# A change to a kernel

A Trainium2 kernel in raw Bass. Each change is traced through the code before it is run; then its result is given, and at the end why.

## The inputs

From the reference program:

~~~python
kernel_name = 'mk_gnn_resnorm_d2_gnn_r8_a79f28'
~~~

The reference program's inputs, by name, type and shape:

~~~text
x: float32 [12500, 64]
src: int32 [200000]
dst: int32 [200000]
edge_attr_16: float32 [200000, 16]
edge_attr_32: float32 [200000, 32]
L0_gnn_W_node: float32 [64, 64]
L0_gnn_W_edge: float32 [16, 4]
L0_gnn_attn_src: float32 [4, 16]
L0_gnn_attn_dst: float32 [4, 16]
L0_gnn_ln_gamma: float32 [64]
L0_gnn_ln_beta: float32 [64]
L1_gnn_W1: float32 [160, 128]
L1_gnn_b1: float32 [128]
L1_gnn_W2: float32 [128, 64]
L1_gnn_b2: float32 [64]
L1_gnn_Wn: float32 [64, 64]
L1_gnn_bn: float32 [64]
~~~

## The kernel

This version passes the check below. Parts that the changes do not touch are left out, as marked.

~~~python
from contextlib import ExitStack
import concourse.bass as bass
from concourse import mybir
F32 = mybir.dt.float32
BF16 = mybir.dt.bfloat16
I32 = mybir.dt.int32
ALU = mybir.AluOpType
ACT = mybir.ActivationFunctionType
AX = mybir.AxisListType
P = 128
N, E = 12500, 200000
D, H, HD = 64, 4, 16
F16, F32E = 16, 32
HID = 128
RECV = HID + D
SLOPE, EPS_SOFTMAX, EPS_LN = 0.2, 1e-8, 1e-5
LANE = 1568
NE = P * LANE
NB = 100
NP = P * NB
NC = 10
QUADS = [(0, 4), (4, 8), (8, NC)]
NPC = NC // 2
NK = NB // NC
REAL_Q = N // NB
ROW = D + 2 * H
ZCOL, MCOL = D, D + H
C0 = 32
K0 = LANE // C0
RING0 = 4
G0E = P // F16
C1 = 8
K1 = LANE // C1
RING1 = 4
BANK = 512
LOW = BANK - 1
HIGH = LANE - LOW
G1E = P // F32E
WEIGHT_DMAS_0, WEIGHT_DMAS_1 = 3, 9
XPARTS = 5
SPREAD = 5
TABS = 4
ZERO_COLS = 2048
NOWHERE = 1 << 20
def build(nc, x, xT2, src, dst, e16g, e32g, W_node2, W_nodeT2, attn2, W_edge_bd, W1e_bd, W1n, gamma, beta,
          b1, W2, b2, bn, out):
    table0 = nc.dram_tensor("table0", (NP, ROW), F32).ap()
    dst_term = nc.dram_tensor("dst_term", (NE, H), F32).ap()
    rows0 = nc.dram_tensor("rows0", (NE, ROW), F32).ap()
    table1s = nc.dram_tensor("table1s", (NP, HID), F32).ap()
    table1d = nc.dram_tensor("table1d", (NP, HID), F32).ap()
    recv_term = nc.dram_tensor("recv_term", (NE, HID), F32).ap()
    rows1 = nc.dram_tensor("rows1", (NE, HID), F32).ap()
# ... lines 54 to 59 left out
    rows1_p = rows1.rearrange("(p t) c -> p t c", t=LANE)
    recv_p = recv_term.rearrange("(p t) c -> p t c", t=LANE)
    x_q = x.rearrange("(q b) c -> q b c", b=NB)
    out_q = out.rearrange("(q b) c -> q b c", b=NB)
    with ExitStack() as ctx:
        ctx.enter_context(nc.allow_non_contiguous_dma(reason="one column of the small tables: a few elements"))
        def sb(name, shape, dt=F32):
            return ctx.enter_context(nc.sbuf_tensor(name, shape, dt))
        def sem(name):
            return ctx.enter_context(nc.semaphore(name))
        ps = ctx.enter_context(nc.psum_tensor("ps", [P, 8, 512], F32))
        src_idx = sb("src_idx", [P, LANE], I32)
        same = sb("same", [P, LANE])
# ... lines 73 to 80 left out
        same_segT = sb("same_segT", [P, P])
# ... lines 82 to 86 left out
        w1e_bd = sb("w1e_bd", [P, G1E * HID])
# ... lines 88 to 122 left out
        edge_arena = sb("edge_arena", [P, (RING0 + 2) * C0 * ROW])
        edge_terms = [sb(f"edge_terms{r}", [P, 4, P]) for r in range(4)]
        def part(arena, at, *shape):
            size = 1
            for s in shape:
                size *= s
            flat = arena[:, at:at + size]
            if len(shape) == 1:
                return flat
            if len(shape) == 2:
                return flat.rearrange("p (a b) -> p a b", b=shape[1])
            return flat.rearrange("p (a b c) -> p a b c", b=shape[1], c=shape[2])
        G0 = [part(edge_arena, s * C0 * ROW, C0, ROW) for s in range(RING0)]
        R0 = [part(edge_arena, (RING0 + r) * C0 * ROW, C0, ROW) for r in range(2)]
        W1R = C1 * HID
        G1 = [part(edge_arena, s * W1R, C1, HID) for s in range(RING1)]
        X1 = [part(edge_arena, (RING1 + s) * W1R, C1, HID) for s in range(RING1)]
        H1 = [part(edge_arena, (2 * RING1 + s) * W1R, C1, HID) for s in range(RING1)]
        score = sb("score", [P, C0, H])
        expo = sb("expo", [P, C0, 2 * H])
        wq = sb("wq", [P, C0, 2 * H])
        node_arena = sb("node_arena", [P, 13120])
        dst_i = part(node_arena, 0, LANE).bitcast(I32)
        LW = LANE + 2
# ... lines 147 to 173 left out
        var = part(node_arena, 11706, NC)
        rstd = part(node_arena, 11716, NC)
        big_a = part(node_arena, 4160, H, P)
        big_b = part(node_arena, 4672, H, P)
        big_c = part(node_arena, 5184, H, P)
        mc = part(node_arena, 5696, H)
        RG1 = [part(node_arena, r * NC * HID, NC, HID) for r in range(2)]
        rgT = [part(node_arena, 6560 + j * 4 * P, 4 * P) for j in range(len(QUADS))]
        b2_part = part(node_arena, 0, NB, D)
        fin = [part(node_arena, 2560 + r * NC * D, NC, D) for r in range(2)]
        PAIRS = NB // 2
        weights_in, weights1_in = sem("weights_in"), sem("weights1_in")
        xT_in = [sem(f"xT_in{i}") for i in range(XPARTS)]
# ... lines 187 to 219 left out
        start_ix_ready = sem("start_ix_ready")
        pss_stored, pds_stored, pds_scattered = [sem("pss_st0"), sem("pss_st1")], [sem("pds_st0"), sem("pds_st1")], [sem("pds_sc0"), sem("pds_sc1")]
        lane_recv_in = sem("lane_recv_in")
        lead_in = sem("lead_in")
        ix1_ready = sem("ix1_ready")
        gathered1 = [sem(f"gathered1_{s}") for s in range(RING1)]
        recv_in = [sem(f"recv_in{s}") for s in range(RING1)]
        e32_in = [sem(f"e32_in{s}") for s in range(RING1)]
        edge1_mm, pre_ready, relu_done = sem("edge1_mm"), sem("pre_ready"), sem("relu_done")
        dv1, rows1_ready, recv_used = sem("dv1"), sem("rows1_ready"), sem("recv_used")
        rows1_stored = [sem(f"rows1_stored{s}") for s in range(RING1)]
        carry1_mm, carry1_cp = sem("carry1_mm"), sem("carry1_cp")
        rg1_in, rg1_used, end1_ix_ready = [sem("rg1_in0"), sem("rg1_in1")], sem("rg1_used"), sem("end1_ix_ready")
        sel1_ready, rgT_mm, rgT_ready, agg_mm, agg_used = sem("sel1_ready"), sem("rgT_mm"), sem("rgT_ready"), sem("agg_mm"), sem("agg_used")
        dvf, var1_ready, std1_ready, fin_ready = sem("dvf"), sem("var1_ready"), sem("std1_ready"), sem("fin_ready")
        fin_stored = [sem("fin_stored0"), sem("fin_stored1")]
        block = ctx.enter_context(nc.Block())
        TABG = [min(3, PAIRS - 3 * g) for g in range((PAIRS + 2) // 3)]
        COLS = [(c, min(BANK, LANE + 1 - c)) for c in range(0, LANE + 1, BANK)]
        @block.sync
        def _(sp):
# ... lines 241 to 266 left out
            for c in range(2):
                sp.dma_start(edge_terms[c][:, :, :], e16g[:, 4 * c:4 * c + 4, :]).then_inc(e16_in[c], 16)
            sp.wait_ge(upto_ready, 1)
            sp.dma_start(upto[1:P, 0:1], upto[0:P - 1, NB:NB + 1]).then_inc(wraps_in, 16)
            sp.wait_ge(terms_scattered, 16 * NB)
            sp.dma_start(node_wide[:, 0:LANE * H], dst_term_p).then_inc(terms_in, 16)
            def chunk0(c, slot, it):
                par = slot % 2
                for z in range(2):
                    sp.dma_start(recv_flat[:, bass.ds(c * (2 * ZERO_COLS) + z * ZERO_COLS, ZERO_COLS)],
                                 zeros[:, :]).then_inc(recv_zeroed, 16)
                sp.wait_ge(edge_mm, c + 1)
                if not (isinstance(c, int) and c + 2 >= K0):
                    sp.dma_start(edge_terms[par][:, :, :], e16g[:, bass.ds(c * 4 + 8, 4), :]).then_inc(e16_in[par], 16)
                sp.wait_ge(rows0_ready, c + 2)
                sp.dma_start(rows0_p[:, bass.ds(c * C0, C0), :], R0[par]).then_inc(rows0_stored[par], 16)
# ... lines 283 to 292 left out
            def tables(k, r):
                sp.wait_ge(pss_out, k * NPC + (NPC + 2))
                sp.dma_start(table1s_q[:, bass.ds(k * NC, NC), :], PSs[r]).then_inc(pss_stored[r], 16)
                sp.wait_ge(pds_out, k * NPC + (NPC + 2))
                sp.dma_start(table1d_q[:, bass.ds(k * NC, NC), :], PDs[r]).then_inc(pds_stored[r], 16)
            def node_rows(k, r):
                sp.wait_ge(node0_used, k + 1)
                sp.dma_start(xc[r], x_q[:, bass.ds(k * NC + 2 * NC, NC), :]).then_inc(xh_in[r], 16)
                sp.dma_start(hc[r], table0_q[:, bass.ds(k * NC + 2 * NC, NC), :]).then_inc(xh_in[r], 16)
            node_rows(0, 0)
            with sp.Fori(0, NK // 2 - 2) as it:
                for r in range(2):
                    node_rows(it * 2 + (r + 1), 1 - r)
                    tables(it * 2 + r, r)
            node_rows(NK - 3, 1)
            for k in range(NK - 4, NK):
                tables(k, k % 2)
            for s in range(RING1):
                sp.dma_start(edge_terms[s][:, 0:2, :], e32g[:, 2 * s:2 * s + 2, :]).then_inc(e32_in[s], 16)
            for r in range(2):
                sp.wait_ge(pds_scattered[r], 16 * (NB // 2 + 1))
            for s in range(RING1 - 1):
                sp.dma_start(X1[s], recv_p[:, s * C1:s * C1 + C1, :]).then_inc(recv_in[s], 16)
            sp.wait_ge(recv_used, 1)
            sp.dma_start(X1[3], recv_p[:, 3 * C1:4 * C1, :]).then_inc(recv_in[3], 16)
            def chunk1(c, s, loads):
                if loads:
                    sp.wait_ge(edge1_mm, c + 1)
                    sp.dma_start(edge_terms[s][:, 0:2, :], e32g[:, bass.ds(c * 2 + 2 * RING1, 2), :]).then_inc(e32_in[s], 16)
                    sp.wait_ge(recv_used, c + 2)
                    sp.dma_start(X1[s], recv_p[:, bass.ds(c * C1 + RING1 * C1, C1), :]).then_inc(recv_in[s], 16)
                sp.wait_ge(rows1_ready, c + 2)
                sp.dma_start(rows1_p[:, bass.ds(c * C1, C1), :], H1[s]).then_inc(rows1_stored[s], 16)
            with sp.Fori(0, K1 // RING1 - 1) as it:
                for s in range(RING1):
                    chunk1(it * RING1 + s, s, True)
            for c in range(K1 - RING1, K1):
                chunk1(c, c % RING1, False)
            def store_out(k, r):
                sp.wait_ge(fin_ready, k + 1)
                sp.dma_start(out_q[:, bass.ds(k * NC, NC), :], fin[r][0:REAL_Q]).then_inc(fin_stored[r], 16)
            with sp.Fori(0, NK // 2) as it:
                for r in range(2):
                    store_out(it * 2 + r, r)
# ... lines 337 to 344 left out
        def _(pool):
# ... lines 346 to 369 left out
            def gather0(slot):
                for u in range(C0):
                    pool.indirect_dma_start(G0[slot][:, u, :], None, table0,
                                            bass.IndirectOffsetOnAxis(ap=ix[slot][:, u:u + 1], axis=0)).then_inc(gathered0[slot], 16)
# ... lines 374 to 378 left out
            def gather_columns(lo, hi):
                for t in range(lo, hi):
                    slot, u = divmod(t, C0)
                    if u == 0:
                        pool.wait_ge(ix0_ready, slot + 1)
                    pool.indirect_dma_start(G0[slot][:, u, :], None, table0,
                                            bass.IndirectOffsetOnAxis(ap=ix[slot][:, u:u + 1], axis=0)).then_inc(gathered0[slot], 16)
            def scatter_terms(lo, hi):
                for b in range(lo, hi):
                    pool.indirect_dma_start(dst_term, bass.IndirectOffsetOnAxis(ap=start_idx[:, b:b + 1], axis=0),
                                            a_dst[:, b, :], None, bounds_check=NE - 1, oob_is_err=False).then_inc(terms_scattered, 16)
            gather_columns(0, C0)
            pool.wait_ge(terms_zeroed, 64)
# ... lines 392 to 411 left out
            def gather_last(r, rows, RG, done):
                for b in range(NC):
                    pool.indirect_dma_start(RG[r][:, b, :], None, rows,
                                            bass.IndirectOffsetOnAxis(ap=end_ix[r][:, b:b + 1], axis=0)).then_inc(done[r], 16)
            def scatter_first(r):
                for b in range(NC):
                    pool.indirect_dma_start(recv_term, bass.IndirectOffsetOnAxis(ap=start_ix[r][:, b:b + 1], axis=0),
                                            PDs[r][:, b, :], None, bounds_check=NE - 1, oob_is_err=False).then_inc(pds_scattered[r], 16)
            for par in range(2):
                pool.wait_ge(rows0_stored[par], 16 * (1 + K0 // 2 + (1 - par)))
# ... lines 422 to 444 left out
            for k in range(NK - 4, NK):
                pool.wait_ge(pds_out, k * NPC + NPC + 2)
                pool.wait_ge(start_ix_ready, k + 1)
                scatter_first(k % 2)
            def gather1(slot):
                for u in range(C1):
                    pool.indirect_dma_start(G1[slot][:, u, :], None, table1s,
                                            bass.IndirectOffsetOnAxis(ap=ix[slot][:, u:u + 1], axis=0)).then_inc(gathered1[slot], 16)
            for r in range(2):
                pool.wait_ge(pss_stored[r], 16 * (NK // 2 + 1))
                pool.wait_ge(pds_stored[r], 16 * (NK // 2 + 1))
            pool.indirect_dma_start(X1[3][:, C1 - 1, :], None, table1d,
                                    bass.IndirectOffsetOnAxis(ap=ends_i[:, 0:1], axis=0)).then_inc(lane_recv_in, 16)
            for slot in range(RING1):
                pool.wait_ge(ix1_ready, slot + 1)
                gather1(slot)
            pool.reg_mov(gather_turn, RING1 + 1)
            pool.reg_mov(free_turn, 1)
            with pool.Fori(0, K1 // RING1 - 1) as it:
                for slot in range(RING1):
                    pool.wait_ge(nodes_ready, 1)
                    pool.wait_ge(ix1_ready, gather_turn)
                    pool.wait_ge(relu_done, free_turn)
                    pool.reg_add(gather_turn, gather_turn, 1)
                    pool.reg_add(free_turn, free_turn, 1)
                    gather1(slot)
            for s in range(RING1):
                pool.wait_ge(rows1_stored[s], 16 * (K1 // RING1 + 1))
            for r in range(2):
                pool.wait_ge(end1_ix_ready, r + 1)
                gather_last(r, rows1, RG1, rg1_in)
            pool.reg_mov(gather_turn, 3)
            with pool.Fori(0, NK // 2 - 1) as it:
                for r in range(2):
                    pool.wait_ge(nodes_ready, 1)
# ... lines 480 to 483 left out
        def _(pe):
            def mm(out_, lhsT, rhs, start=True, stop=True):
                return pe.matmul(out_, lhsT, rhs, start=start, stop=stop)
            pe.wait_ge(weights_in, 16 * WEIGHT_DMAS_0)
            mm(ps[:, 7, 0:2 * H], wnT2[:, :], acat[:, :]).then_inc(fused_mm, 1)
            pe.wait_ge(fused_in, 1)
            for g, m in enumerate(TABG):
# ... lines 491 to 511 left out
            pe.wait_ge(seg_mm, 1)
            mm(ps[:, 7, 128:256], ones[:, :], below[:, 0, :]).then_inc(fused_mm, 1)
            pe.wait_ge(seg_mm, 2)
            pe.transpose(ps[:, 7, 256:384], same_seg[:, :], ident[:, :]).then_inc(fused_mm, 1)
            def scores(c, par, it2):
                pe.wait_ge(e16_in[par], it2 * 16 + 16)
                pe.wait_ge(edge_mm_free, c + 1)
                for g in range(4):
                    last = mm(ps[:, par, 32 * g:32 * g + 32], edge_terms[par][:, g, :], we_bd[:, :])
                last.then_inc(edge_mm, 1)
# ... lines 522 to 540 left out
            def carry(k):
                pe.wait_ge(sel_ready, k + 1)
                pe.wait_ge(cc_ready, k + 1)
                for b in range(NC):
                    last = mm(ps[:, b // 5, (b % 5) * ROW:(b % 5 + 1) * ROW], carry_sel[:, b, :], carry0[:, :])
                last.then_inc(carried, 1)
            def project(k, r, next_carry):
                def turned(g):
                    pe.transpose(ps[:, 2 + (r + g) % 2, 0:P], x1c[r][:, 2 * g:2 * g + 2, :].rearrange("p a b -> p (a b)"),
                                 ident[:, :]).then_inc(x1T_mm, 1)
                pe.wait_ge(x1_ready, k + 1)
                turned(0)
                for g in range(NPC):
                    turn = (r + g) % 2
                    if g + 1 < NPC:
                        turned(g + 1)
                    pe.wait_ge(x1T_ready, k * NPC + (g + 1))
                    pe.wait_ge(pss_out, k * NPC + (g + 1))
                    for j in range(2):
                        last = mm(ps[:, 4 + turn, j * HID:(j + 1) * HID], x1T[turn], w1n[:, j, 0:HID])
                    last.then_inc(send_mm, 1)
                    pe.wait_ge(pds_out, k * NPC + (g + 1))
                    for j in range(2):
                        o = ps[:, 6 + turn, j * RECV:(j + 1) * RECV]
                        mm(o, x1T[turn], w1n[:, j, HID:HID + RECV], True, False)
                        last = mm(o, ones3[:, :], bias_parts[:, :], False, True)
                    last.then_inc(recv_mm, 1)
                    if g == 2 and next_carry:
                        carry(k + 2)
# ... lines 570 to 572 left out
            carry(1)
            with pe.Fori(0, NK // 2 - 1) as it:
                for r in range(2):
                    project(it * 2 + r, r, True)
            for k in (NK - 2, NK - 1):
                project(k, k % 2, False)
            pe.wait_ge(pss_out, NB // 2 + 2)
            pe.wait_ge(pds_out, NB // 2 + 2)
            def edge1(c, s, it):
                pe.wait_ge(e32_in[s], it * 16 + 16)
                pe.wait_ge(pre_ready, c + 1)
                for g in range(2):
                    last = mm(ps[:, 2 * s + g, :], edge_terms[s][:, g, :], w1e_bd[:, :])
                last.then_inc(edge1_mm, 1)
            with pe.Fori(0, K1 // RING1) as it:
                for s in range(RING1):
                    edge1(it * RING1 + s, s, it)
            pe.wait_ge(rows1_ready, K1 + 1)
            pe.wait_ge(pre_ready, K1 + RING1)
            mm(ps[:, 0, 0:P], H1[(K1 - 1) % RING1][:, C1 - 1, :], same_segT[:, :]).then_inc(carry1_mm, 1)
            pe.wait_ge(carry1_cp, 1)
            mm(ps[:, 1, 0:D], rgT[0][:, 0:P], w2[:, :]).then_inc(carry1_mm, 1)
            pe.wait_ge(carry1_cp, 2)
            def node1(k, r, it):
                pe.wait_ge(rg1_in[r], it * (16 * NC) + 16 * NC)
                pe.wait_ge(rgT_ready, k * len(QUADS) + len(QUADS))
# ... lines 599 to 615 left out
        def _(act):
            def ix_copy(slot, cols, width, ready):
                act.activation(ix[slot][:, 0:width], src_idx[:, cols], ACT.Copy).then_inc(ready, 1)
            for s in range(2):
                act.sem_inc(row_free[s], 1)
# ... lines 621 to 627 left out
            with act.Fori(0, NB // 2) as j:
                for i in range(2):
                    act.wait_ge(row_ready[i], j + 1)
                    act.activation(junk_a[i][:, 0:HIGH], rows[i][:, BANK:LANE + 1], ACT.Sign, bias=node_half[:, bass.ds(j * 2 + i, 1)],
                                   scale=-1.0, accum_out=sign_sum[:, bass.ds(j * 2 + i, 1)]).then_inc(row_free[i], 1)
            def turn0(c, slot, copies):
                act.wait_ge(expo_ready, c + 1)
                act.activation(wq[:, :, :], expo[:, :, :], ACT.Exp).then_inc(wq_ready, 1)
                if copies:
                    ix_copy(slot, bass.ds(c * C0 + RING0 * C0, C0), C0, ix0_ready)
# ... lines 638 to 645 left out
            act.activation(big_c, big_b, ACT.Exp).then_inc(carry_exp, 1)
            def root(turn, variance, std):
                act.wait_ge(variance, turn + 1)
                act.activation(rstd, var, ACT.Sqrt, bias=eps[:, 0:1], scale=1.0 / D).then_inc(std, 1)
            def carries_out(k):
                act.wait_ge(carried, k + 1)
                act.wait_ge(cc_free, k + 1)
                act.activation(cc.rearrange("p (a b) c -> p a (b c)", a=2), ps[:, 0:2, 0:5 * ROW], ACT.Copy).then_inc(cc_ready, 1)
            def project(k, r, pairs):
                def transposed(g):
                    turn = (r + g) % 2
                    act.wait_ge(x1T_mm, k * NPC + (g + 1 + NPC))
                    act.activation(x1T[turn], ps[:, 2 + turn, 0:P], ACT.Copy).then_inc(x1T_ready, 1)
                for g in pairs:
                    turn = (r + g) % 2
                    pair = slice(2 * g, 2 * g + 2)
                    if g == 0:
                        transposed(0)
                    if g + 1 < NPC:
                        transposed(g + 1)
                    act.wait_ge(send_mm, k * NPC + (g + 1))
                    act.activation(PSs[r][:, pair, :].rearrange("p b f -> p (b f)"), ps[:, 4 + turn, 0:2 * HID],
                                   ACT.Copy).then_inc(pss_out, 1)
                    bank = ps[:, 6 + turn, 0:2 * RECV].rearrange("p (b f) -> p b f", f=RECV)
                    act.wait_ge(recv_mm, k * NPC + (g + 1))
                    act.activation(PDs[r][:, pair, :], bank[:, :, 0:HID], ACT.Copy)
                    act.activation(node_wide[:, bass.ds(k * (NC * D) + 2 * g * D, 2 * D)].rearrange("p (b f) -> p b f", f=D),
                                   bank[:, :, HID:RECV], ACT.Copy).then_inc(pds_out, 1)
            def slots(k, r, it):
                act.wait_ge(pss_stored[r], it * 16 + 16)
                act.wait_ge(pds_stored[r], it * 16 + 16)
                act.wait_ge(pds_scattered[r], it * (16 * NC) + 16)
                act.reg_add(spare, spare, 1)
                act.activation(start_ix[r][:, :], start_idx[:, bass.ds(k * NC, NC)], ACT.Copy).then_inc(start_ix_ready, 1)
            def turn(k, r, it, last=False):
                act.wait_ge(e8_ready, k + 1)
                act.activation(f8, e8, ACT.Exp).then_inc(f8_ready, 1)
                if r is not None:
                    slots(k - 1, r, it)
                    project(k - 1, r, (0, 1, 2))
                root(k * 2, var_ready, std_ready)
                if not last:
                    carries_out(k + 1)
                if r is not None:
                    project(k - 1, r, (3, 4))
                root(k * 2 + 1, var_ready, std_ready)
            spare = act.alloc_register("spare")
            act.reg_mov(spare, 0)
            carries_out(0)
            turn(0, None, None)
            with act.Fori(0, NK // 2 - 1) as it:
                for r in range(2):
                    turn(it * 2 + (r + 1), r, it)
            turn(NK - 1, 0, NK // 2 - 1, last=True)
            slots(NK - 1, 1, NK // 2 - 1)
            project(NK - 1, 1, range(NPC))
            def turn1(c, s, it, copies):
                act.wait_ge(rows1_stored[s], it * 16 + 16)
                act.wait_ge(pre_ready, c + (1 + RING1))
                act.activation(H1[s], G1[s], ACT.Relu).then_inc(relu_done, 1)
                if copies:
                    ix_copy(s, bass.ds(c * C1 + RING1 * C1, C1), C1, ix1_ready)
            with act.Fori(0, K1 // RING1 - 1) as it:
                for s in range(RING1):
                    turn1(it * RING1 + s, s, it, True)
            for c in range(K1 - RING1, K1):
                turn1(c, c % RING1, c // RING1, False)
            def turned(k, r):
                for n, (lo, hi) in enumerate(QUADS):
                    act.wait_ge(rgT_mm, k * len(QUADS) + (n + 1))
                    act.activation(rgT[n][:, 0:(hi - lo) * P], ps[:, 4 + n, 0:(hi - lo) * P], ACT.Copy).then_inc(rgT_ready, 1)
                act.activation(end_ix[r][:, :], end_idx[:, bass.ds(k * NC + 2 * NC, NC)], ACT.Copy).then_inc(end1_ix_ready, 1)
            act.wait_ge(carry1_cp, 2)
            turned(0, 0)
            with act.Fori(0, NK // 2 - 1) as it:
                for r in range(2):
                    turned(it * 2 + (r + 1), 1 - r)
# ... lines 723 to 727 left out
        def _(dve):
            done = [0]
            def link(ins):
                done[0] += 1
                ins.then_inc(dv, 1)
                dve.wait_ge(dv, done[0])
            tt, ts, stt, scan = dve.tensor_tensor, dve.tensor_scalar, dve.scalar_tensor_tensor, dve.tensor_tensor_scan
            for s in range(2):
                dve.sem_inc(row_free[s], 1)
            dve.sem_inc(edge_mm_free, 2)
            dve.sem_inc(pds_out, 2)
            dve.sem_inc(cc_free, 1)
            dve.sem_inc(pre_ready, RING1)
            dve.sem_inc(agg_used, 2)
            dve.sem_inc(x1T_mm, NPC)
            dve.sem_inc(rgT_ready, len(QUADS))
            dve.memset(end_idx[:, NB:NB + 2 * NC], 0)
            dve.memset(R0[1][:, C0 - 1, :], 0.0).then_inc(rows0_ready, 1)
            dve.wait_ge(fused_mm, 1)
# ... lines 747 to 773 left out
            def not_before(k):
                return ts(below[:, :, :], iota_q[:, :, :], lows[:, k], None, ALU.is_ge)
            def lanes_hot(k, r):
                stt(onehot[r], iota_q[:, :, :], nexts[:, k], below[:, :, :], ALU.is_lt, ALU.mult).then_inc(onehot_ready, 1)
            link(not_before(slice(0, 1)))
            lanes_hot(slice(0, 1), 0)
            rows = [ps[:, 4 * i, :] for i in range(2)]
            STEPSC = 6
# ... lines 782 to 784 left out
                    def step(ins):
                        n[0] += 1
                        ins.then_inc(dvc, 1)
                        dve.wait_ge(dvc, it * (2 * STEPSC) + (r * STEPSC + n[0]))
# ... lines 789 to 832 left out
            link(tt(same[:, 0:1], ends[:, 0:1], ends[:, 2:3], ALU.is_equal))
            ts(below[:, 0, :], ident[:, :], ends[:, 3:4], None, ALU.mult).then_inc(seg_mm, 1)
            dve.wait_ge(fused_mm, 2)
            stt(same_seg[:, :], ps[:, 7, 128:256], ends[:, 0:1], earlier[:, :], ALU.is_equal, ALU.mult).then_inc(seg_mm, 1)
            dve.wait_ge(fused_mm, 3)
            dve.tensor_copy(same_segT[:, :], ps[:, 7, 256:384]).then_inc(seg_mm, 1)
            dve.wait_ge(weights1_in, 16 * WEIGHT_DMAS_1)
            for j in range(2):
# ... lines 841 to 851 left out
            link(tt(bias_rest[:, :], bias_rest[:, :], mid, ALU.subtract))
            stt(bias_parts[:, :], bias_rest[:, :], mine[2], bias_sum[:, :], ALU.mult, ALU.add).then_inc(own_term, 1)
            terms = node_wide[:, 0:LANE * H].rearrange("p (t h) -> p t h", h=H)
            dve.wait_ge(terms_in, 16)
# ... lines 856 to 860 left out
            def wide(ap, shape):
                return ap.to_broadcast(shape)
            def turn0(c, slot, it):
# ... lines 864 to 866 left out
                M = R[:, :, MCOL:ROW]
# ... lines 868 to 872 left out
                dve.wait_ge(edge_mm_free, c + 3)
                stt(score[:, :, :], score[:, :, :], SLOPE, score[:, :, :], ALU.mult, ALU.max).then_inc(dv0, 1)
                dve.wait_ge(dv0, c * 4 + 2)
                dve.wait_ge(rows0_stored[par], it * 32 + (16 * (slot // 2) + 16))
# ... lines 877 to 885 left out
                feats = G[:, :, 0:D].rearrange("p t (h d) -> p t h d", d=HD)
                tt(feats, feats, wide(wq[:, :, 0:H].unsqueeze(3), [P, C0, H, HD]), ALU.mult).then_inc(dv0, 1)
                dve.wait_ge(dv0, c * 4 + 4)
                dve.wait_ge(rows0_ready, c + 1)
# ... lines 890 to 906 left out
            link(dve.tensor_reduce(mc, big_a, AX.X, ALU.max))
            tt(big_b, big_a, wide(mc.unsqueeze(2), [P, H, P]), ALU.subtract).then_inc(carry_exp, 1)
            dve.wait_ge(carry_exp, 2)
            tt(big_c, big_c, seg4, ALU.mult).then_inc(carry_ready, 1)
# ... lines 911 to 915 left out
            def choose(k, ready):
                ts(carry_sel[:, :, :], iota_q[:, :, :], firsts[:, bass.ds(k, 1)], None, ALU.is_equal).then_inc(ready, 1)
            def norm(chain, turn, variance, std):
                chain(dve.tensor_reduce(mu, ya, AX.X, ALU.add))
                chain(ts(mu, mu, 1.0 / D, None, ALU.mult))
                chain(tt(ya, ya, wide(mu.unsqueeze(2), [P, NC, D]), ALU.subtract))
                chain(tt(sq, ya, ya, ALU.mult))
                dve.tensor_reduce(var, sq, AX.X, ALU.add).then_inc(variance, 1)
                dve.wait_ge(std, turn + 1)
                chain(dve.reciprocal(rstd, rstd))
            def chained(sem_, start, steps):
                n = [0]
                def chain(ins):
                    n[0] += 1
                    ins.then_inc(sem_, 1)
                    dve.wait_ge(sem_, start + n[0])
                def end():
                    assert n[0] == steps, n[0]
                return chain, end
            STEPS0 = 24
            def node0(k, r, it, first=False, more=True):
                chain, end = chained(dvn, k * STEPS0, STEPS0)
                RG, x1 = RG0[r], x1c[r]
# ... lines 939 to 960 left out
                dve.sem_inc(cc_free, 1)
                ts(end_ix[r][:, :], end_idx[:, bass.ds(k * NC + 2 * NC, NC)], 1.0, None, ALU.mult).then_inc(end_ix_ready, 1)
                chain(tt(ya, ya, sq, ALU.add))
                chain(tt(ya, ya, hc[r][:, :, 0:D], ALU.add))
# ... lines 965 to 971 left out
                if not first:
                    dve.wait_ge(x1T_mm, k * NPC)
                tt(x1, ya, wide(rstd.unsqueeze(2), [P, NC, D]), ALU.mult).then_inc(x1_ready, 1)
                end()
            choose(0, sel_ready)
            node0(0, 0, 0, first=True)
            with dve.Fori(0, NK // 2 - 1) as it:
                for r in range(2):
                    node0(it * 2 + (r + 1), 1 - r, it + r)
            node0(NK - 1, 1, NK // 2 - 1, more=False)
            dve.wait_ge(pds_out, NB // 2 + 2)
            for r in range(2):
                dve.wait_ge(pss_stored[r], 16 * (NK // 2 + 1))
            own = node_wide[:, :].rearrange("p (b d) -> p b d", d=D)
            link(tt(b2_part, wide(has[:, :].unsqueeze(2), [P, NB, D]), wide(row_bc[:, 2:3, :], [P, NB, D]), ALU.mult))
            link(tt(own, own, b2_part, ALU.add))
            link(dve.memset(H1[RING1 - 1][:, C1 - 1, :], 0.0))
            dve.sem_inc(rows1_ready, 1)
            dve.wait_ge(lane_recv_in, 16)
            HOLDS, STEPS1 = C1, 2 * C1 - 1
            def turn1(c, s, it, start, first=False, final=False):
                X, Xb = X1[s], X1[(s - 1) % RING1]
                Hc, Hb = H1[(s - 1) % RING1], H1[(s - 2) % RING1]
                if not final:
                    dve.wait_ge(recv_in[s], it * 16 + 16)
                if not first:
                    dve.wait_ge(relu_done, c)
                    dve.wait_ge(rows1_ready, c)
                n = 0
                for u in range(C1):
                    if not final:
                        if u:
                            dve.wait_ge(dv1, start + (n - (0 if first else 1)))
                        stt(X[:, u, :], X[:, u - 1, :] if u else Xb[:, C1 - 1, :], same[:, bass.ds(c * C1 + u, 1)],
                            X[:, u, :], ALU.mult, ALU.add).then_inc(dv1, 1)
                        n += 1
                    if not first:
                        if u:
                            dve.wait_ge(dv1, start + (n - (0 if final else 1)))
                        a = stt(Hc[:, u, :], Hc[:, u - 1, :] if u else Hb[:, C1 - 1, :], same[:, bass.ds(c * C1 - C1 + u, 1)],
                                Hc[:, u, :], ALU.mult, ALU.add)
                        if u < C1 - 1:
                            a.then_inc(dv1, 1)
                            n += 1
                        else:
                            a.then_inc(rows1_ready, 1)
                if final:
                    return
                assert n == (HOLDS if first else STEPS1)
                dve.wait_ge(dv1, start + n)
                dve.wait_ge(gathered1[s], it * (16 * C1) + 16 * C1)
                tt(G1[s], G1[s], X, ALU.add).then_inc(recv_used, 1)
                dve.wait_ge(recv_used, c + 1)
                dve.wait_ge(edge1_mm, c + 1)
                for g in range(2):
                    part_g = G1[s][:, G1E * g:G1E * g + G1E, :].rearrange("p t f -> p (t f)")
                    last = tt(part_g, part_g, ps[:, 2 * s + g, :], ALU.add)
                last.then_inc(pre_ready, 1)
            turn1(0, 0, 0, 0, first=True)
            with dve.Fori(0, K1 // RING1 - 1) as it:
                for i in range(RING1):
                    c = it * RING1 + (i + 1)
                    turn1(c, (i + 1) % RING1, it + (i + 1) // RING1, it * (RING1 * STEPS1) + (HOLDS + i * STEPS1))
            for c in range(K1 - RING1 + 1, K1):
                turn1(c, c % RING1, c // RING1, HOLDS + (c - 1) * STEPS1)
            turn1(K1, K1 % RING1, K1 // RING1, HOLDS + (K1 - 1) * STEPS1, final=True)
            dve.wait_ge(rg0_in[0], 16 * NB // 2)
            dve.wait_ge(rg0_in[1], 16 * NB // 2)
            dve.tensor_copy(end_ix[0][:, :], end_idx[:, 0:NC])
            link(dve.tensor_copy(end_ix[1][:, :], end_idx[:, NC:2 * NC]))
            dve.sem_inc(end1_ix_ready, 2)
            dve.wait_ge(carry1_mm, 1)
            dve.tensor_copy(rgT[0][:, 0:P], ps[:, 0, 0:P]).then_inc(carry1_cp, 1)
            dve.wait_ge(carry1_mm, 2)
            dve.tensor_copy(carry1[:, :], ps[:, 1, 0:D]).then_inc(carry1_cp, 1)
            STEPS2 = 7
            def node1(k, r, it, more=True):
                chain, end = chained(dvf, k * STEPS2, STEPS2)
                five = lambda a: a.rearrange("p (a b) d -> p a b d", b=5)
                dve.wait_ge(agg_mm, k + 1)
                if more:
                    choose(k + 1, sel1_ready)
                chain(tt(five(ya), ps[:, 2 * r:2 * r + 2, 0:5 * D].rearrange("p a (b d) -> p a b d", d=D),
                         wide(inv_deg[:, bass.ds(k * NC, NC)].rearrange("p (a b) -> p a b", b=5).unsqueeze(3), [P, 2, 5, D]), ALU.mult))
                dve.sem_inc(agg_used, 1)
                chain(tt(ya, ya, node_wide[:, bass.ds(k * (NC * D), NC * D)].rearrange("p (b d) -> p b d", d=D), ALU.add))
                norm(chain, k, var1_ready, std1_ready)
                dve.wait_ge(fin_stored[r], it * 16 + 16)
                tt(fin[r], ya, wide(rstd.unsqueeze(2), [P, NC, D]), ALU.mult).then_inc(fin_ready, 1)
                dve.wait_ge(fin_ready, k + 1)
                end()
# ... lines 1063 to 1068 left out
def kernel(**inputs):
# ... lines 1070 to 1075 left out
    def grouped(v, per):
        f = v.shape[1]
        v = lanes(v, 0).reshape(P, LANE // per, per, f)
        return np.ascontiguousarray(v.transpose(2, 3, 1, 0).reshape(per * f, LANE // per, P))
    def placed(shape, blocks):
        m = np.zeros(shape, blocks[0][2].dtype)
        for row, col, v in blocks:
            m[row:row + v.shape[0], col:col + v.shape[1]] = v
        return m
    W1 = a["L1_gnn_W1"]
    arrays = {
# ... lines 1087 to 1093 left out
        "W_nodeT2_d": np.ascontiguousarray(np.tile(a["L0_gnn_W_node"].T, (1, 2))),
# ... lines 1095 to 1104 left out
    args = [nc.dram_tensor(n, v.shape, mybir.dt.from_np(v.dtype), kind="ExternalInput").ap() for n, v in arrays.items()]
    args.append(nc.dram_tensor("out_d", (N, D), F32, kind="ExternalOutput").ap())
# ... lines 1107 to 1109 left out
~~~

## The check

Each version is built for the chip and then run in the instruction-level simulator with its race detector on. The run must end, and the outputs must be finite and agree with the reference within bounds. A version can fail by a data race, a semaphore race, a deadlock, NaN or inf, wrong values, a read of memory that it has not written, or a refusal by the build. The simulator fills memory that was never written with NaN and refuses most reads of bytes that still belong to an earlier tile.

## Change 1, to the kernel above

~~~diff
--- before.py
+++ after.py
@@ -29,7 +29,7 @@
 K0 = LANE // C0
 RING0 = 4
 G0E = P // F16
-C1 = 8
+C1 = 16
 K1 = LANE // C1
 RING1 = 4
 BANK = 512
@@ -136,8 +136,7 @@
         R0 = [part(edge_arena, (RING0 + r) * C0 * ROW, C0, ROW) for r in range(2)]
         W1R = C1 * HID
         G1 = [part(edge_arena, s * W1R, C1, HID) for s in range(RING1)]
-        X1 = [part(edge_arena, (RING1 + s) * W1R, C1, HID) for s in range(RING1)]
-        H1 = [part(edge_arena, (2 * RING1 + s) * W1R, C1, HID) for s in range(RING1)]
+        H1 = [part(edge_arena, (RING1 + r) * W1R, C1, HID) for r in range(2)]
         score = sb("score", [P, C0, H])
         expo = sb("expo", [P, C0, 2 * H])
         wq = sb("wq", [P, C0, 2 * H])
@@ -177,6 +176,12 @@
         big_b = part(node_arena, 4672, H, P)
         big_c = part(node_arena, 5184, H, P)
         mc = part(node_arena, 5696, H)
+        T1 = C1 + 1
+        F1 = [part(node_arena, i * HID * T1, HID * T1) for i in range(5)]
+        F1_f = [f.rearrange("p (f t) -> p f t", t=T1) for f in F1]
+        hold1, XF1, HF1 = (0, 1), 2, (3, 4)
+        X1 = part(node_arena, 5 * HID * T1, C1, HID)
+        lead = part(node_arena, 5 * HID * T1 + W1R, HID)
         RG1 = [part(node_arena, r * NC * HID, NC, HID) for r in range(2)]
         rgT = [part(node_arena, 6560 + j * 4 * P, 4 * P) for j in range(len(QUADS))]
         b2_part = part(node_arena, 0, NB, D)
@@ -223,11 +228,12 @@
         lead_in = sem("lead_in")
         ix1_ready = sem("ix1_ready")
         gathered1 = [sem(f"gathered1_{s}") for s in range(RING1)]
-        recv_in = [sem(f"recv_in{s}") for s in range(RING1)]
+        recv_in, x1_used, xf_ready, xf_free = sem("recv_in"), sem("x1_used"), sem("xf_ready"), sem("xf_free")
+        hold1_ready, scanned1, psum1_free, arena_free = sem("hold1_ready"), sem("scanned1"), sem("psum1_free"), sem("arena_free")
         e32_in = [sem(f"e32_in{s}") for s in range(RING1)]
         edge1_mm, pre_ready, relu_done = sem("edge1_mm"), sem("pre_ready"), sem("relu_done")
-        dv1, rows1_ready, recv_used = sem("dv1"), sem("rows1_ready"), sem("recv_used")
-        rows1_stored = [sem(f"rows1_stored{s}") for s in range(RING1)]
+        dv1, rows1_ready = sem("dv1"), sem("rows1_ready")
+        rows1_stored = [sem(f"rows1_stored{r}") for r in range(2)]
         carry1_mm, carry1_cp = sem("carry1_mm"), sem("carry1_cp")
         rg1_in, rg1_used, end1_ix_ready = [sem("rg1_in0"), sem("rg1_in1")], sem("rg1_used"), sem("end1_ix_ready")
         sel1_ready, rgT_mm, rgT_ready, agg_mm, agg_used = sem("sel1_ready"), sem("rgT_mm"), sem("rgT_ready"), sem("agg_mm"), sem("agg_used")
@@ -308,26 +314,26 @@
             for k in range(NK - 4, NK):
                 tables(k, k % 2)
             for s in range(RING1):
-                sp.dma_start(edge_terms[s][:, 0:2, :], e32g[:, 2 * s:2 * s + 2, :]).then_inc(e32_in[s], 16)
+                sp.dma_start(edge_terms[s][:, :, :], e32g[:, 4 * s:4 * s + 4, :]).then_inc(e32_in[s], 16)
             for r in range(2):
                 sp.wait_ge(pds_scattered[r], 16 * (NB // 2 + 1))
-            for s in range(RING1 - 1):
-                sp.dma_start(X1[s], recv_p[:, s * C1:s * C1 + C1, :]).then_inc(recv_in[s], 16)
-            sp.wait_ge(recv_used, 1)
-            sp.dma_start(X1[3], recv_p[:, 3 * C1:4 * C1, :]).then_inc(recv_in[3], 16)
-            def chunk1(c, s, loads):
+            sp.wait_ge(arena_free, 1)
+            sp.dma_start(X1, recv_p[:, 0:C1, :]).then_inc(recv_in, 16)
+            def chunk1(c, s, loads, follows=True):
+                r = s % 2
+                if follows:
+                    sp.wait_ge(x1_used, c + 1)
+                    sp.dma_start(X1, recv_p[:, bass.ds(c * C1 + C1, C1), :]).then_inc(recv_in, 16)
                 if loads:
                     sp.wait_ge(edge1_mm, c + 1)
-                    sp.dma_start(edge_terms[s][:, 0:2, :], e32g[:, bass.ds(c * 2 + 2 * RING1, 2), :]).then_inc(e32_in[s], 16)
-                    sp.wait_ge(recv_used, c + 2)
-                    sp.dma_start(X1[s], recv_p[:, bass.ds(c * C1 + RING1 * C1, C1), :]).then_inc(recv_in[s], 16)
+                    sp.dma_start(edge_terms[s][:, :, :], e32g[:, bass.ds(c * 4 + 4 * RING1, 4), :]).then_inc(e32_in[s], 16)
                 sp.wait_ge(rows1_ready, c + 2)
-                sp.dma_start(rows1_p[:, bass.ds(c * C1, C1), :], H1[s]).then_inc(rows1_stored[s], 16)
+                sp.dma_start(rows1_p[:, bass.ds(c * C1, C1), :], H1[r]).then_inc(rows1_stored[r], 16)
             with sp.Fori(0, K1 // RING1 - 1) as it:
                 for s in range(RING1):
                     chunk1(it * RING1 + s, s, True)
-            for c in range(K1 - RING1, K1):
-                chunk1(c, c % RING1, False)
+            for c in range(K1 // RING1 * RING1 - RING1, K1):
+                chunk1(c, c % RING1, c + RING1 < K1, c + 1 < K1)
             def store_out(k, r):
                 sp.wait_ge(fin_ready, k + 1)
                 sp.dma_start(out_q[:, bass.ds(k * NC, NC), :], fin[r][0:REAL_Q]).then_inc(fin_stored[r], 16)
@@ -453,7 +459,8 @@
             for r in range(2):
                 pool.wait_ge(pss_stored[r], 16 * (NK // 2 + 1))
                 pool.wait_ge(pds_stored[r], 16 * (NK // 2 + 1))
-            pool.indirect_dma_start(X1[3][:, C1 - 1, :], None, table1d,
+            pool.wait_ge(arena_free, 1)
+            pool.indirect_dma_start(lead, None, table1d,
                                     bass.IndirectOffsetOnAxis(ap=ends_i[:, 0:1], axis=0)).then_inc(lane_recv_in, 16)
             for slot in range(RING1):
                 pool.wait_ge(ix1_ready, slot + 1)
@@ -468,8 +475,12 @@
                     pool.reg_add(gather_turn, gather_turn, 1)
                     pool.reg_add(free_turn, free_turn, 1)
                     gather1(slot)
-            for s in range(RING1):
-                pool.wait_ge(rows1_stored[s], 16 * (K1 // RING1 + 1))
+            for c in range(K1 // RING1 * RING1, K1):
+                pool.wait_ge(ix1_ready, c + 1)
+                pool.wait_ge(relu_done, c - RING1 + 1)
+                gather1(c % RING1)
+            for r in range(2):
+                pool.wait_ge(rows1_stored[r], 16 * (K1 // 2 + 1))
             for r in range(2):
                 pool.wait_ge(end1_ix_ready, r + 1)
                 gather_last(r, rows1, RG1, rg1_in)
@@ -580,16 +591,18 @@
             pe.wait_ge(pds_out, NB // 2 + 2)
             def edge1(c, s, it):
                 pe.wait_ge(e32_in[s], it * 16 + 16)
-                pe.wait_ge(pre_ready, c + 1)
-                for g in range(2):
-                    last = mm(ps[:, 2 * s + g, :], edge_terms[s][:, g, :], w1e_bd[:, :])
+                pe.wait_ge(psum1_free, c + 1)
+                for g in range(4):
+                    last = mm(ps[:, 4 * (s % 2) + g, :], edge_terms[s][:, g, :], w1e_bd[:, :])
                 last.then_inc(edge1_mm, 1)
             with pe.Fori(0, K1 // RING1) as it:
                 for s in range(RING1):
                     edge1(it * RING1 + s, s, it)
+            for c in range(K1 // RING1 * RING1, K1):
+                edge1(c, c % RING1, c // RING1)
             pe.wait_ge(rows1_ready, K1 + 1)
-            pe.wait_ge(pre_ready, K1 + RING1)
-            mm(ps[:, 0, 0:P], H1[(K1 - 1) % RING1][:, C1 - 1, :], same_segT[:, :]).then_inc(carry1_mm, 1)
+            pe.wait_ge(psum1_free, K1 + 2)
+            mm(ps[:, 0, 0:P], H1[(K1 - 1) % 2][:, C1 - 1, :], same_segT[:, :]).then_inc(carry1_mm, 1)
             pe.wait_ge(carry1_cp, 1)
             mm(ps[:, 1, 0:D], rgT[0][:, 0:P], w2[:, :]).then_inc(carry1_mm, 1)
             pe.wait_ge(carry1_cp, 2)
@@ -699,17 +712,37 @@
             turn(NK - 1, 0, NK // 2 - 1, last=True)
             slots(NK - 1, 1, NK // 2 - 1)
             project(NK - 1, 1, range(NPC))
-            def turn1(c, s, it, copies):
-                act.wait_ge(rows1_stored[s], it * 16 + 16)
-                act.wait_ge(pre_ready, c + (1 + RING1))
-                act.activation(H1[s], G1[s], ACT.Relu).then_inc(relu_done, 1)
+            def hold_1(c, r):
+                act.activation(F1_f[hold1[r]][:, :, 1:T1], same[:, bass.ds(c * C1, C1)].unsqueeze(1).to_broadcast([P, HID, C1]),
+                               ACT.Copy).then_inc(hold1_ready, 1)
+            def recv_1(c):
+                act.wait_ge(recv_in, c * 16 + 16)
+                act.wait_ge(xf_free, c + 1)
+                act.activation(F1_f[XF1][:, :, 1:T1].rearrange("p f t -> p t f"), X1, ACT.Copy).then_inc(xf_ready, 1)
+                act.sem_inc(x1_used, 1)
+            def turn1(c, s, copies, follows=True, holds=True):
+                r = s % 2
+                act.wait_ge(pre_ready, c + 1)
+                act.wait_ge(rows1_ready, c + 1)
+                act.activation(F1_f[HF1[r]][:, :, 1:T1].rearrange("p f t -> p t f"), G1[s], ACT.Relu).then_inc(relu_done, 1)
                 if copies:
                     ix_copy(s, bass.ds(c * C1 + RING1 * C1, C1), C1, ix1_ready)
+                if follows:
+                    recv_1(c + 1)
+                act.wait_ge(scanned1, c + 2)
+                act.wait_ge(rows1_stored[r], (c - r) * 8 + 16)
+                act.activation(H1[r], F1_f[HF1[r]][:, :, 1:T1].rearrange("p f t -> p t f"), ACT.Copy).then_inc(rows1_ready, 1)
+                if holds:
+                    hold_1(c + 2, r)
+            act.wait_ge(arena_free, 1)
+            for r in range(2):
+                hold_1(r, r)
+            recv_1(0)
             with act.Fori(0, K1 // RING1 - 1) as it:
                 for s in range(RING1):
-                    turn1(it * RING1 + s, s, it, True)
-            for c in range(K1 - RING1, K1):
-                turn1(c, c % RING1, c // RING1, False)
+                    turn1(it * RING1 + s, s, True)
+            for c in range(K1 // RING1 * RING1 - RING1, K1):
+                turn1(c, c % RING1, c + RING1 < K1, c + 1 < K1, c + 2 < K1)
             def turned(k, r):
                 for n, (lo, hi) in enumerate(QUADS):
                     act.wait_ge(rgT_mm, k * len(QUADS) + (n + 1))
@@ -737,7 +770,7 @@
             dve.sem_inc(edge_mm_free, 2)
             dve.sem_inc(pds_out, 2)
             dve.sem_inc(cc_free, 1)
-            dve.sem_inc(pre_ready, RING1)
+            dve.sem_inc(psum1_free, 2)
             dve.sem_inc(agg_used, 2)
             dve.sem_inc(x1T_mm, NPC)
             dve.sem_inc(rgT_ready, len(QUADS))
@@ -985,62 +1018,64 @@
             own = node_wide[:, :].rearrange("p (b d) -> p b d", d=D)
             link(tt(b2_part, wide(has[:, :].unsqueeze(2), [P, NB, D]), wide(row_bc[:, 2:3, :], [P, NB, D]), ALU.mult))
             link(tt(own, own, b2_part, ALU.add))
-            link(dve.memset(H1[RING1 - 1][:, C1 - 1, :], 0.0))
+            dve.memset(F1_f[hold1[0]][:, :, 0:1], 0.0)
+            link(dve.memset(F1_f[hold1[1]][:, :, 0:1], 0.0))
             dve.sem_inc(rows1_ready, 1)
+            dve.sem_inc(scanned1, 1)
+            dve.sem_inc(arena_free, 1)
             dve.wait_ge(lane_recv_in, 16)
-            HOLDS, STEPS1 = C1, 2 * C1 - 1
-            def turn1(c, s, it, start, first=False, final=False):
-                X, Xb = X1[s], X1[(s - 1) % RING1]
-                Hc, Hb = H1[(s - 1) % RING1], H1[(s - 2) % RING1]
-                if not final:
-                    dve.wait_ge(recv_in[s], it * 16 + 16)
+            dve.tensor_copy(F1_f[XF1][:, :, 0:1], lead.unsqueeze(2)).then_inc(xf_free, 1)
+            STEPS_1 = 4
+            by_edge = lambda i: F1_f[i][:, :, 1:T1].rearrange("p f t -> p t f")
+            def sums1(c, r, turn):
+                dve.wait_ge(dv1, turn * STEPS_1 + 1)
+                dve.wait_ge(relu_done, c + 1)
+                scan(F1[HF1[r]], F1[hold1[r]], F1[HF1[r]], 0.0, ALU.mult, ALU.add).then_inc(scanned1, 1)
+            def lead1(c, r):
+                dve.wait_ge(scanned1, c + 1)
+                dve.wait_ge(rows1_ready, c + 1)
+                dve.tensor_copy(F1_f[HF1[r]][:, :, 0:1], F1_f[HF1[1 - r]][:, :, C1:T1]).then_inc(dv1, 1)
+            def turn1(c, s, it, first=False):
+                r = s % 2
+                if first:
+                    dve.sem_inc(dv1, 1)
+                else:
+                    lead1(c - 1, 1 - r)
+                dve.wait_ge(gathered1[s], it * (16 * C1) + 16 * C1)
+                dve.wait_ge(edge1_mm, c + 1)
+                pre = G1[s].rearrange("p t f -> p (t f)")
+                tt(pre, pre, ps[:, 4 * r:4 * r + 4, :].rearrange("p a b -> p (a b)"), ALU.add).then_inc(psum1_free, 1)
                 if not first:
-                    dve.wait_ge(relu_done, c)
-                    dve.wait_ge(rows1_ready, c)
-                n = 0
-                for u in range(C1):
-                    if not final:
-                        if u:
-                            dve.wait_ge(dv1, start + (n - (0 if first else 1)))
-                        stt(X[:, u, :], X[:, u - 1, :] if u else Xb[:, C1 - 1, :], same[:, bass.ds(c * C1 + u, 1)],
-                            X[:, u, :], ALU.mult, ALU.add).then_inc(dv1, 1)
-                        n += 1
-                    if not first:
-                        if u:
-                            dve.wait_ge(dv1, start + (n - (0 if final else 1)))
-                        a = stt(Hc[:, u, :], Hc[:, u - 1, :] if u else Hb[:, C1 - 1, :], same[:, bass.ds(c * C1 - C1 + u, 1)],
-                                Hc[:, u, :], ALU.mult, ALU.add)
-                        if u < C1 - 1:
-                            a.then_inc(dv1, 1)
-                            n += 1
-                        else:
-                            a.then_inc(rows1_ready, 1)
-                if final:
-                    return
-                assert n == (HOLDS if first else STEPS1)
-                dve.wait_ge(dv1, start + n)
-                dve.wait_ge(gathered1[s], it * (16 * C1) + 16 * C1)
-                tt(G1[s], G1[s], X, ALU.add).then_inc(recv_used, 1)
-                dve.wait_ge(recv_used, c + 1)
-                dve.wait_ge(edge1_mm, c + 1)
-                for g in range(2):
-                    part_g = G1[s][:, G1E * g:G1E * g + G1E, :].rearrange("p t f -> p (t f)")
-                    last = tt(part_g, part_g, ps[:, 2 * s + g, :], ALU.add)
-                last.then_inc(pre_ready, 1)
-            turn1(0, 0, 0, 0, first=True)
-            with dve.Fori(0, K1 // RING1 - 1) as it:
+                    sums1(c - 1, 1 - r, c)
+                dve.wait_ge(xf_ready, c + 1)
+                dve.wait_ge(hold1_ready, c + 1)
+                dve.wait_ge(xf_free, c + 1)
+                scan(F1[XF1], F1[hold1[r]], F1[XF1], 0.0, ALU.mult, ALU.add).then_inc(dv1, 1)
+                if first:
+                    dve.memset(F1_f[HF1[1]][:, :, C1:T1], 0.0)
+                dve.wait_ge(dv1, c * STEPS_1 + 2)
+                dve.wait_ge(psum1_free, c + 3)
+                tt(G1[s], G1[s], by_edge(XF1), ALU.add).then_inc(pre_ready, 1)
+                dve.tensor_copy(F1_f[XF1][:, :, 0:1], F1_f[XF1][:, :, C1:T1]).then_inc(dv1, 1)
+                dve.wait_ge(pre_ready, c + 1)
+                dve.wait_ge(dv1, c * STEPS_1 + 3)
+                dve.sem_inc(xf_free, 1)
+                dve.sem_inc(dv1, 1)
+            turn1(0, 0, 0, first=True)
+            with dve.Fori(0, K1 // RING1) as it:
                 for i in range(RING1):
-                    c = it * RING1 + (i + 1)
-                    turn1(c, (i + 1) % RING1, it + (i + 1) // RING1, it * (RING1 * STEPS1) + (HOLDS + i * STEPS1))
-            for c in range(K1 - RING1 + 1, K1):
-                turn1(c, c % RING1, c // RING1, HOLDS + (c - 1) * STEPS1)
-            turn1(K1, K1 % RING1, K1 // RING1, HOLDS + (K1 - 1) * STEPS1, final=True)
+                    turn1(it * RING1 + (i + 1), (i + 1) % RING1, it + (i + 1) // RING1)
+            turn1(K1 - 1, (K1 - 1) % RING1, (K1 - 1) // RING1)
+            lead1(K1 - 1, (K1 - 1) % 2)
+            sums1(K1 - 1, (K1 - 1) % 2, K1)
             dve.wait_ge(rg0_in[0], 16 * NB // 2)
             dve.wait_ge(rg0_in[1], 16 * NB // 2)
             dve.tensor_copy(end_ix[0][:, :], end_idx[:, 0:NC])
             link(dve.tensor_copy(end_ix[1][:, :], end_idx[:, NC:2 * NC]))
             dve.sem_inc(end1_ix_ready, 2)
             dve.wait_ge(carry1_mm, 1)
+            for r in range(2):
+                dve.wait_ge(rows1_stored[r], 16 * (K1 // 2 + 1))
             dve.tensor_copy(rgT[0][:, 0:P], ps[:, 0, 0:P]).then_inc(carry1_cp, 1)
             dve.wait_ge(carry1_mm, 2)
             dve.tensor_copy(carry1[:, :], ps[:, 1, 0:D]).then_inc(carry1_cp, 1)
~~~

### Trace

1. Hunks in order.
- `C1 = 16`: K1 = 98, K1//RING1 = 24, two chunks (96, 97) outside the rings.
- `H1` becomes two buffers in `edge_arena`; the `X1` ring is removed.
- `node_arena`: five planes `F1` of 128*17, one `X1`, and `lead`.
- Semaphores: `recv_in` becomes single; `x1_used, xf_ready, xf_free, hold1_ready, scanned1, psum1_free, arena_free` are new; `recv_used` goes; `rows1_stored` shrinks to two.
- SP: four groups per load, one X1 load in flight, tail of six chunks.
- Pool: lead gather into `lead`, tail gathers, new `rows1_stored` counts.
- PE: four banks per chunk, `4 * (s % 2) + g`, with a tail.
- ACT: holds, transposes of X1, relu into `HF1`, copy back into `H1`.
- DVE: seeds, then scans over [feature, 17] planes instead of single-edge steps.

2. Space. `edge_arena` has 6*32*72 = 13824 elements. G1 takes 0..8192 and H1 8192..12288, which fits. In `node_arena`, F1 ends at 10880, X1 at 12928 and lead at 13056, within 13120. The layout of lines 147 to 173 is left out, so overlap of these planes with unseen layer-0 pieces is not judged. H1 overlays R0 (9216 on). Pool waits `rows0_stored` before gathering, and the first H1 write follows `pre_ready`, hence `gathered1`. That closes H1 against R0.

3. Edge loads and PE. Chunk 97 uses groups 388..391 of 1568/4 = 392. SP's loop loads chunks 4..95; the tail, with `c + RING1 < K1` at c = 92 and 93, loads 96 and 97. PE's tail wait is 24*16+16 = 400, and slot 0 receives 1+23+1 = 25 loads = 400. Banks: chunk 2 reuses 0..3 after `psum1_free` >= 3, and the seed of 2 plus chunk 0's `tt` gives 3. At the end 98+2 = 100 equals K1+2. The four-bank operand of that `tt` is one PSUM input beside SBUF, which is legal for VectorE.

4. Gathers. Pool's 23 trips cover chunks 4..95. The tail waits `relu_done` 93 and 94 for chunks 96 and 97, the relus of 92 and 93 having freed slots 0 and 1. DVE turn 97 needs `gathered1[1]` = 24*256+256 = 6400, and 25 gathers of 256 give 6400. The initial four `ix1_ready` copies are left out.

5. `dv1`. Each DVE turn adds lead (or `sem_inc` at first), scan, copy, `sem_inc`: four. The waits c*4+2 and c*4+3 match. The last `sums1(97, 1, 98)` waits 393 = 392 + the last lead. The loop runs c = 1..96 with parity `r = s % 2`, then 97.

6. Meaning of the scan. Hold column 0 is 0 by memset, so each feature restarts from the value in data column 0, the lead. Columns 1..16 hold `same`. XF column 0 comes from `lead`, then from column 16. For HF, chunk 0's lead is column 16 of HF1[1], set by the memset in the first turn. Is that memset finished at `lead1(0, 0)`? It precedes the `tensor_copy` whose `dv1` value 3 is awaited, and the VectorE queue is strict FIFO.

7. Can relu of chunk 1 overwrite HF1[1] column 16 before `lead1(0, 0)` reads it? ACT waits `rows1_ready` 2, which follows the chunk 0 copy, which waits `scanned1` 2, which follows that lead. The same chain holds for every c. Hold refill `hold_1(c + 2, r)` comes after `scanned1` c+2, so both scans of chunk c have read that plane. No fault there.

8. Deadlock? DVE turn c needs `rows1_ready` c, given in ACT turn c-2 after `scanned1` c, which DVE turn c-1 gives after relu c-2. ACT's `recv_1(c)` needs `xf_free` c+1 from the end of DVE turn c-1 and the X1 load, which SP issues after H1 of c-2. These run strictly forward. `arena_free` is raised before DVE waits for `lane_recv_in`, so no cycle.

9. H1 reuse: `(c - r) * 8 + 16` gives 16 for c = 0 and 32 for c = 2, so chunk 2 waits for the store of chunk 0. The seed of 16 is in left-out lines; the passing wait `it * 16 + 16` at it = 0 shows one existed. Pool's final 16*50 = 800 is 49 stores plus that seed on each semaphore.

10. X1 reuse. There is only one X1. ACT does `act.activation(..., X1, ACT.Copy).then_inc(xf_ready, 1)` and then a bare `act.sem_inc(x1_used, 1)`, with no wait on `xf_ready` between. SP does `sp.wait_ge(x1_used, c + 1)` and then overwrites X1 by DMA. Does `x1_used` mean that the activation has finished reading? The Trainium skill's PSUM page says a semaphore operation on the sequencer may fire once earlier instructions are dispatched; only an increment attached to the engine instruction, or one on a drain, signals completion. So `x1_used` alone does not order the read before the DMA.

11. Does another line order it? Middle trip: SP reaches chunk c >= 1 only after `wait_ge(rows1_ready, c + 1)` in chunk c-1. That value comes from the ACT copy into H1 of chunk c-1, issued after `recv_1(c)` on a strict FIFO queue. So for c >= 1 the read of X1 is finished, which narrows step 10.

12. First trip, c = 0: SP issues the load of chunk 0 into X1 and immediately waits `x1_used` 1, then issues chunk 1's load. ACT runs `recv_1(0)`: the activation over 16*128 = 2048 elements per partition, then the bare increment. No `rows1_ready`, `xf_ready` or other completion of that activation stands before SP's second load. The DMA write of X1 and the ACT read of X1 are therefore unordered.

13. The other bare increments stand after waits: `dve.sem_inc(xf_free, 1)` follows waits on `pre_ready` and `dv1`; `rows1_ready`, `scanned1` and `arena_free` follow `link`. The tail: DVE writes `rgT[0]` over F1[3] after `carry1_mm`, itself after `rows1_ready` 99. Pool's RG1 gathers over the hold planes follow the last stores. Both are ordered.

14. Counts, layout and scan algebra hold. The one open place is X1 at the first trip: ACT's read against SP's second load, joined only by a sequencer increment. The race detector is expected to report it before any value is compared. The doubt left is whether the simulator treats ACT's bare `sem_inc` as following completion; in that case the version would pass. Forecast: a data race on X1.

Verdict before the run: it fails with a data race (chance of passing: 36 in 100).

### Result

The version failed with a data race.

~~~text
RaceCondition: Single-core race (core 0)
WRITE(node_arena) without proper synchronization with prior op READ(node_arena) which is Activation instruction #456, but this WRITE is only synchronized with Activation instructions through #453. The current op is SDMA packets on HWDGE queue of SP (qSPDynamicHW) engines 0,1,2,3,4,5,6,7,8,9,10,11,12,13,14,15 (#295 on engine 0).
Prior Instruction I-4182 : ACT Activation wait:S[xf_free]>=1 out=[dt.float32@node_arena_set+4353:[[13120, 128], [1, 16], [17, 128]]] in=[dt.float32@node_arena_set+10880:[[13120, 128], [1, 2048]], 0, 1, 0] func=ActivationFunctionType.Copy  update:S[xf_ready]++1
Current Instruction I-413 :  SP DMACopy out=[dt.float32@node_arena_set+10880:[[13120, 128], [1, 2048]], R64[SP_bcreg0_lo:SP_bcreg0_hi]] in=[dt.float32@recv_term_set:R[SP_tmp_411][[200704, 128], [1, 2048]], R64[SP_bcreg0_lo:SP_bcreg0_hi]] queue=qSPDynamicHW mode=Copy oob_is_err=True cce_op=AluOpType.bypass single_packet=False ant_dge_precooked=True  update:S[recv_in]+=16
~~~

## Trying a fix

Steps 10 and 12 found this: Activation #456 is `recv_1(0)` reading X1 at 10880, while SP's I-413, `chunk1`'s load to 10880, is ordered only through #453. SP must wait on `xf_ready`, attached to that activation; the bare `x1_used` then has no use.

~~~diff
--- before.py
+++ after.py
@@ -229,5 +229,5 @@
         ix1_ready = sem("ix1_ready")
         gathered1 = [sem(f"gathered1_{s}") for s in range(RING1)]
-        recv_in, x1_used, xf_ready, xf_free = sem("recv_in"), sem("x1_used"), sem("xf_ready"), sem("xf_free")
+        recv_in, xf_ready, xf_free = sem("recv_in"), sem("xf_ready"), sem("xf_free")
         hold1_ready, scanned1, psum1_free, arena_free = sem("hold1_ready"), sem("scanned1"), sem("psum1_free"), sem("arena_free")
         e32_in = [sem(f"e32_in{s}") for s in range(RING1)]
@@ -323,5 +323,5 @@
                 r = s % 2
                 if follows:
-                    sp.wait_ge(x1_used, c + 1)
+                    sp.wait_ge(xf_ready, c + 1)
                     sp.dma_start(X1, recv_p[:, bass.ds(c * C1 + C1, C1), :]).then_inc(recv_in, 16)
                 if loads:
@@ -720,5 +720,4 @@
                 act.wait_ge(xf_free, c + 1)
                 act.activation(F1_f[XF1][:, :, 1:T1].rearrange("p f t -> p t f"), X1, ACT.Copy).then_inc(xf_ready, 1)
-                act.sem_inc(x1_used, 1)
             def turn1(c, s, copies, follows=True, holds=True):
                 r = s % 2
~~~

`xf_ready` reaches c + 1 when the activation of `recv_1(c)` completes, so X1 has been read before load c + 1. Its next increment needs that load, so no count runs ahead of SP's wait. The load for chunk c comes before that wait, so no cycle arises. What remains is a later fault that the early stop hid, such as planes over left-out layouts; the printed counts hold, so passing is likely. Chance of passing: 84 in 100.

The patched version passed the check.

The pass confirms that ordering SP's reload behind the completed read removes the reported race, and no later fault shows in the simulator; the patched version was not run on a chip. The patch cures the fault and adds no order beyond it: SP needs exactly that activation's completion. It gives up only the redundant `x1_used`, and the rest of change 1 stays. The "must" before the patch is too strong: ACT could instead wait for `xf_ready` to reach c + 1 before its bare increment of `x1_used`, and SP's old wait would then be enough.

## Why change 1 failed

The deciding rule is on the Trainium skill's PSUM page: a semaphore operation run by the sequencer can fire once prior instructions are dispatched; an increment attached to the engine instruction, or one on a drain, signals completion.

Before the change, SP's reload of an X1 slot waited on `recv_used`, which VectorE's `tt(G1[s], G1[s], X, ALU.add).then_inc(recv_used, 1)` raised itself.

By that rule a chip is exposed too: the load could overwrite X1 while ACT reads it. Whether bytes would really be lost there is not run.

The trace in hindsight. The forecast of a data race was right. Steps 10 and 12 decided it. Step 11 rightly narrowed it to the first trip: for c >= 1, the wait on `rows1_ready` at the end of the previous call of `chunk1` already covers the read.

Step 6 holds for the memset: the completion of the `tensor_copy` behind it on the in-order VectorE queue is awaited through `dv1` before `lead1(0, 0)` reads, and the patched version keeps those lines.

The result settles step 14's doubt about the bare `sem_inc`: the race detector does not take it as following completion of the activation. Step 2 left unseen layer-0 pieces unjudged, and steps 4 and 9 rested on copies or seeds in left-out lines; the patched version's pass shows no fault there. Step 13 says too broadly that the other bare increments stand after waits: opening seeds such as `dve.sem_inc(psum1_free, 2)` stand before any wait, but they only set starting counts and announce no finished read.

To carry over. When a change releases a buffer to a DMA through a standalone `sem_inc`, check that something orders the DMA after the completion of the last read, such as an increment attached to that read or to a later compute instruction of the same engine, or placed on a drain, which the DMA's issuer waits for, or a wait for that completion before the `sem_inc`. Test the first trip separately, where no wait from an earlier trip covers it.
